# A change to a kernel

A Trainium2 kernel in Tile for eight cores. Each change is traced through the code before it is run; then its result is given, and at the end why.

## The inputs

From the reference program:

~~~python
kernel_name = 'mk_xattn_seq_d2_seqx_r8_d16588'
~~~

The reference program's inputs, by name, type and shape, before any split over the cores:

~~~text
x: bfloat16 [8, 100, 128]
ctx_1024: bfloat16 [8, 1444, 128]
L0_xattn_wq: bfloat16 [128, 1024]
L0_xattn_wk: bfloat16 [128, 1024]
L0_xattn_wv: bfloat16 [128, 1024]
L0_xattn_wo: bfloat16 [1024, 128]
L0_xattn_norm_w: bfloat16 [128]
~~~

## The kernel

This version passes the check below.

~~~python
from concourse import bass, mybir
from concourse.masks import make_identity
BF = mybir.dt.bfloat16
F32 = mybir.dt.float32
ALU = mybir.AluOpType
ACT = mybir.ActivationFunctionType
AX = mybir.AxisListType
ET = mybir.EngineType
NQ, D, NH = 100, 128, 16
NKV = 1444
NT = 12
KT = [122, 122] + [120] * 10
OFF = [sum(KT[:t]) for t in range(NT)]
KW = [128 if t % 4 < 3 and t != 1 or t == NT - 1 else KT[t] for t in range(NT)]
HEADS = [0, 2, 1, 3, *range(4, NH, 2), *range(5, NH, 2)]
GROUPS = [(0, 4), (4, 4), (8, 4), (12, 3)]
LAST = len(GROUPS) - 1
BLOCKS = [(0, 4), (4, 8), (8, 10), (10, 12)]
SHIFT2 = 30.0
def input_shard_spec():
    b = ("core_a", "core_b", "hbm")
    return {
        "x": (b, None, None), "ctx_1024": (b, None, None), "L0_xattn_wv": (None, b), "L0_xattn_wo": (b, None),
    }
def kernel(tc, ins, outs):
    with tc.manual_schedule(engines={ET.PE, ET.Activation, ET.DVE, ET.SP, ET.Pool}):
        body(tc, ins, outs)
def body(tc, ins, outs):
    nc = tc.nc
    x, ctx = ins["x"], ins["ctx_1024"]
    wq, wk, wv, wo = (ins["L0_xattn_" + k] for k in ("wq", "wk", "wv", "wo"))
    nw = ins["L0_xattn_norm_w"]
    out = outs[0]
    v, s, g, pe, sy = nc.vector, nc.scalar, nc.gpsimd, nc.tensor, nc.sync
    with tc.sbuf_pool(name="sb", bufs=1) as sb, tc.sbuf_pool(name="pp", bufs=20) as pp, tc.sbuf_pool(
        name="pl", bufs=2
    ) as pl, tc.psum_pool(name="ps", bufs=4) as ps, tc.psum_pool(name="pc", bufs=2) as pc, tc.psum_pool(
        name="pm", bufs=2
    ) as pm:
        x_sb = sb.tile([NQ, D], BF, name="x_sb")
        nw_sb = sb.tile([D, 1], BF, name="nw_sb")
        wq_sb = sb.tile([D, 256], BF, name="wq_sb")
        wk_sb = sb.tile([D, 256], BF, name="wk_sb")
        wq_my = sb.tile([D, 128], BF, name="wq_my")
        wk_my = sb.tile([D, 128], BF, name="wk_my")
        wv_sb = sb.tile([D, 128], BF, name="wv_sb")
        wo_sb = sb.tile([128, D], BF, name="wo_sb")
        cn = sb.tile([122, NT, D], BF, name="cn")
        c_main = ctx[0, 0:1440, :].rearrange("(p t) d -> p t d", t=NT)
        c_rest = ctx[0, 1440:1444, :].rearrange("(p t) d -> p t d", t=2)
        sy.dma_start(out=x_sb[:], in_=x[0, :, :])
        g.dma_start(out=nw_sb[:], in_=nw[:].unsqueeze(1))
        sy.dma_start(out=wk_sb[:], in_=wk[:, 0:256])
        sy.dma_start(out=wq_sb[:], in_=wq[:, 0:256])
        sy.dma_start(out=cn[0:120, 0:4, :], in_=c_main[:, 0:4, :])
        sy.dma_start(out=cn[120:122, 0:2, :], in_=c_rest)
        sy.dma_start(out=cn[0:120, 4:NT, :], in_=c_main[:, 4:NT, :])
        ones = sb.tile([128, 128], BF, name="ones")
        v.memset(ones[:], 1.0)
        ident = sb.tile([128, 128], BF, name="ident")
        make_identity(nc, ident[:])
        pid = g.partition_id()
        g.dma_start(out=wq_my[:], in_=wq[:, bass.ds(pid * 128, 128)])
        g.dma_start(out=wk_my[:], in_=wk[:, bass.ds(pid * 128, 128)])
        g.dma_start(out=wv_sb[:], in_=wv[:, :])
        g.dma_start(out=wo_sb[:], in_=wo[:, :])
        eps = sb.tile([128, 1], F32, name="eps")
        v.memset(eps[:], 1e-6)
        tiny = sb.tile([128, 2], F32, name="tiny")
        s.preload_act_table_set("natural_log_exp_and_others")
        qT = sb.tile([128, 2, NQ], BF, name="qT")
        cT = sb.tile([D, NKV + 8], BF, name="cT")
        v.memset(cT[:, NKV : NKV + 8], 0.0)
        rl_all = sb.tile([128, 17], F32, name="rl_all")
        v.memset(rl_all[:], 1.0)
        mine = sb.tile([NQ, D], BF, name="mine")
        identf = sb.tile([128, 128], F32, name="identf")
        g.tensor_copy(identf[:], ident[:])
        def warm(n, w=128):
            d = pc.tile([128, 512], F32, name="c")
            for _ in range(n):
                pe.matmul(d[:, 0:w], lhsT=ones[:, 0:128], rhs=ones[:, 0:w], start=True, stop=True)
        def warm2(n):
            d = pc.tile([128, 512], F32, name="c")
            for _ in range(n):
                pe.matmul(d[:, 0:128], lhsT=ones[:, 0:128], rhs=ones[:, 0:128], start=True, stop=True)
        wqT = sb.tile([128, 2, D], BF, name="wqT")
        wvT = sb.tile([128, 2, D], BF, name="wvT")
        v.memset(wqT[:], 0.0)
        v.memset(wvT[:], 0.0)
        wkT = sb.tile([128, 2, D], BF, name="wkT")
        wkT_my = sb.tile([128, D], BF, name="wkT_my")
        ma_my = sb.tile([128, D], BF, name="ma_my")
        ma = sb.tile([128, 8, D], BF, name="ma")
        mx_my = sb.tile([128, 3 * D], BF, name="mx_my")
        mx = sb.tile([128, 8, 3 * D], BF, name="mx")
        def share(dst, src):
            with tc.collective(replica_groups=[list(range(8))], shared_outs=[dst[:]], sems=1) as cc:
                (recv,) = cc.sems
                cc.remote_dma_broadcast_einops(dst[:], src[:], remote_sem=recv, repeat="R p f -> S p R f")
                cc.wait_inc(recv, 16, acquire=[dst[:]])
        def transpose(pool, tag, src, evacs, k=128):
            t_ps = pool.tile([128, 1024], BF, name=tag)
            pe.transpose(t_ps[:, 0:k], src, ident[0:k, 0:k])
            for f in evacs:
                f(t_ps)
        xsq = sb.tile([NQ, D], F32, name="xsq")
        st = sb.tile([NQ, 4], F32, name="st")
        dg = sb.tile([NQ, 2, NQ], BF, name="dg")
        rb = sb.tile([128, 1, NQ], F32, name="rb")
        xT = sb.tile([D, NQ], BF, name="xT")
        xnT = sb.tile([D, NQ], BF, name="xnT")
        qk = sb.tile([D, NH * NQ], BF, name="qk")
        ctp = {}
        def ctx_evac(b, eng):
            o, w = OFF[b * 4], sum(KT[b * 4 : b * 4 + 4])
            eng(cT[:, o : o + w], ctp[b][:, 0:w])
        def ctx_transpose(b, eng):
            t_ps = pm.tile([128, 1024], BF, name="m")
            o = OFF[b * 4]
            for t in range(b * 4, b * 4 + 4):
                k = KT[t]
                pe.transpose(t_ps[:, OFF[t] - o : OFF[t] - o + k], cn[0:k, t, :], ident[0:k, 0:k])
            ctp[b] = t_ps
            if eng:
                ctx_evac(b, eng)
        qkp = {}
        def qk_proj(p0, n):
            qkp[p0] = k_ps = pm.tile([128, 512], F32, name="m")
            for p in range(p0, p0 + n):
                h = HEADS[p]
                w = mx[:, h // 2, 0:D] if h % 2 else ma[:, h // 2, :]
                pe.matmul(k_ps[:, (p - p0) * NQ : (p - p0 + 1) * NQ], lhsT=w, rhs=xnT[:], start=True, stop=True)
        def qk_evac(p0, n, eng):
            eng(qk[:, p0 * NQ : (p0 + n) * NQ], qkp[p0][:, 0 : n * NQ])
        vcopy, scopy = v.tensor_copy, s.copy
        warm(16)
        transpose(pm, "m", x_sb[:], [lambda p: v.tensor_scalar(xT[:], p[:, 0:NQ], nw_sb[:], None, op0=ALU.mult)], NQ)
        s.activation(xsq[:], x_sb[:], ACT.Square, accum_out=st[:, 0:1])
        s.activation(st[:, 1:2], st[:, 0:1], ACT.Ln, bias=eps[0:NQ], scale=1.0 / D)
        s.activation(st[:, 2:3], st[:, 1:2], ACT.Exp, scale=-0.5)
        v.tensor_scalar(dg[:, 0, :], ident[0:NQ, 0:NQ], st[:, 2:3], None, op0=ALU.mult)
        v.scalar_tensor_tensor(
            dg[:, 1, :], ident[0:NQ, 0:NQ], st[:, 2:3], dg[:, 0, :], op0=ALU.mult, op1=ALU.subtract
        )
        warm(3)
        t_ps = pm.tile([128, 1024], BF, name="m")
        for j in range(2):
            pe.transpose(t_ps[:, j * D : (j + 1) * D], wk_sb[:, j * D : (j + 1) * D], ident[:])
        s.copy(wkT[:], t_ps[:, 0 : 2 * D].rearrange("p (j d) -> p j d", j=2))
        warm(2)
        q_ps = ps.tile([128, 512], F32, name="s")
        for j in range(2):
            pe.matmul(
                q_ps[:, j * NQ : (j + 1) * NQ], lhsT=wq_sb[:, j * D : (j + 1) * D], rhs=xT[:], start=True, stop=True
            )
        s.copy(qT[:], q_ps[:, 0 : 2 * NQ].rearrange("p (j q) -> p j q", j=2))
        warm(1)
        r_ps = ps.tile([128, 512], F32, name="s")
        pe.matmul(r_ps[:, 0:NQ], lhsT=ones[0:NQ, :], rhs=dg[:, 0, :], start=True, stop=False)
        c_ps = pm.tile([128, 1024], BF, name="m")
        def c_evac(t0, eng):
            o, w = OFF[t0], KT[t0] + KT[t0 + 1]
            eng(cT[:, o : o + w], c_ps[:, o : o + w])
        def c_part(t0, eng=None):
            for t in (t0, t0 + 1):
                pe.transpose(c_ps[:, OFF[t] : OFF[t] + KT[t]], cn[0 : KT[t], t, :], ident[0 : KT[t], 0 : KT[t]])
            if eng:
                c_evac(t0, eng)
        c_part(0)
        warm(0)
        pe.matmul(r_ps[:, 0:NQ], lhsT=ones[0:NQ, :], rhs=dg[:, 1, :], start=False, stop=True)
        s.copy(rb[:, 0, :], r_ps[:, 0:NQ])
        c_evac(0, scopy)
        k_ps = [ps.tile([128, 512], F32, name="s"), pc.tile([128, 512], F32, name="c")]
        for j in range(2):
            for a in range(2):
                h = slice(a * 64, a * 64 + 64)
                pe.matmul(k_ps[a][:, j * NQ : (j + 1) * NQ], lhsT=wkT[h, j, :], rhs=qT[h, j, :], start=True, stop=True)
        for j in range(2):
            v.tensor_tensor(
                qk[:, j * 200 : (j + 1) * 200].rearrange("p (t q) -> p t q", t=2),
                k_ps[j][:, 0:200].rearrange("p (t q) -> p t q", t=2), rb[:].to_broadcast([128, 2, NQ]), op=ALU.mult,
            )
        g.tensor_tensor(xnT[:], xT[:], rb[:, 0, :], op=ALU.mult)
        warm(3)
        def pair(lhsT, rhs):
            o_ps = pm.tile([128, 512], F32, name="m")
            for a in range(2):
                pe.matmul(o_ps[:, a * D : (a + 1) * D], lhsT=lhsT[:, a, :], rhs=rhs[:], start=True, stop=True)
            return o_ps
        def by_head(dst):
            return [
                lambda p: v.tensor_copy(dst[0:64, 0, :], p[0:64, 0:128]),
                lambda p: v.tensor_copy(dst[64:128, 1, :], p[64:128, 0:128]),
            ]
        def m_a():
            transpose(pc, "c", wq_my[:], by_head(wqT))
        def m_b():
            transpose(pc, "c", wk_my[:], [lambda p: v.tensor_copy(wkT_my[:], p[:, 0:128])])
        def m_c():
            o_ps = pair(wqT, wkT_my)
            v.tensor_copy(ma_my[:], o_ps[:, 0:D])
            share(ma, ma_my)
            v.tensor_copy(mx_my[:, 0:D], o_ps[:, D : 2 * D])
        def wvo_a():
            transpose(pm, "m", wv_sb[:], by_head(wvT))
        def wvo_b():
            o_ps = pair(wvT, wo_sb)
            v.tensor_copy(mx_my[:, D : 3 * D], o_ps[:, 0 : 2 * D])
            share(mx, mx_my)
        def wvo(p):
            h = HEADS[p]
            return mx[:, h // 2, (1 + h % 2) * D : (2 + h % 2) * D]
        CT = sb.tile([D, NH * NQ], BF, name="CT")
        xa = sb.tile([NQ, D], F32, name="xa")
        steps = [(gi, t) for gi in range(len(GROUPS)) for t in range(NT)]
        acc, pts, lss, aps = {}, {}, {}, {}
        def score_first():
            w, k = KW[0], KT[0]
            pts[0] = pt = pp.tile([128, 400], BF, name="pt")
            for a in (0, 200):
                sp = ps.tile([128, 512], F32, name="s")
                pe.matmul(sp[0:w, 0:200], lhsT=cT[:, 0:w], rhs=qk[:, a : a + 200], start=True, stop=True)
                s.activation(pt[0:k, a : a + 200], sp[0:k, 0:200], ACT.Exp)
        def score(i):
            if i == 0:
                return score_first()
            gi, t = steps[i]
            q0, n, k = GROUPS[gi][0] * NQ, GROUPS[gi][1] * NQ, KT[t]
            sp = ps.tile([128, 512], F32, name="s")
            w = KW[t]
            pe.matmul(sp[0:w, 0:n], lhsT=cT[:, OFF[t] : OFF[t] + w], rhs=qk[:, q0 : q0 + n], start=True, stop=True)
            pt = pp.tile([128, 400], BF, name="pt")
            s.activation(pt[0:k, 0:n], sp[0:k, 0:n], ACT.Exp)
            pts[i] = pt
        def add(i):
            gi, t = steps[i]
            n, k = GROUPS[gi][1] * NQ, KT[t]
            eng = v if t % 3 or gi == LAST and t == 9 else g
            if t < 3:
                lss[gi, t] = pts[i]
            else:
                ls = lss[gi, t % 3]
                eng.tensor_tensor(ls[0:k, 0:n], ls[0:k, 0:n], pts[i][0:k, 0:n], op=ALU.add)
        def merge(gi, j):
            n, k = GROUPS[gi][1] * NQ, KT[j]
            a, b = lss[gi, 1], lss[gi, j]
            v.tensor_tensor(a[0:k, 0:n], a[0:k, 0:n], b[0:k, 0:n], op=ALU.add)
        def pv(i):
            gi, t = steps[i]
            n, k = GROUPS[gi][1] * NQ, KT[t]
            if t == 0:
                acc[gi] = pc.tile([128, 512], F32, name="c")
            pe.matmul(
                acc[gi][:, 0:n], lhsT=cn[0:k, t, :], rhs=pts[i][0:k, 0:n], start=(t == 0), stop=(t == NT - 1)
            )
        def evac(gi):
            p0, nh = GROUPS[gi]
            v.tensor_copy(CT[:, p0 * NQ : (p0 + nh) * NQ], acc[gi][:, 0 : nh * NQ])
        def l_mm(l_ps, src, k, nh, first, last):
            n = nh * NQ
            for h in range(nh):
                w = min(128, n - h * NQ)
                pe.matmul(
                    l_ps[0:w, h : h + 1], lhsT=src[0:k, h * NQ : h * NQ + w], rhs=ones[0:k, 0:1],
                    start=(first and h == 0), stop=last, skip_group_check=True,
                )
        def sums(gi):
            aps[gi, "l"] = l_ps = pm.tile([128, 512], F32, name="m")
            l_mm(l_ps, lss[gi, 1], 122, GROUPS[gi][1], True, True)
        def recip(gi):
            p0, nh = GROUPS[gi]
            v.reciprocal(rl_all[0:NQ, p0 : p0 + nh], aps[gi, "l"][0:NQ, 0:nh])
        def a_mm(gi, h0, h1):
            p0 = GROUPS[gi][0]
            aps[gi, h0] = pm.tile([128, 512], F32, name="m")
            for h in range(h0, h1):
                pe.matmul(
                    aps[gi, h0][0:NQ, (h - h0) * D : (h - h0 + 1) * D], lhsT=CT[:, (p0 + h) * NQ : (p0 + h + 1) * NQ],
                    rhs=wvo(p0 + h), start=True, stop=True,
                )
        def a_add(gi, h0, h):
            p = GROUPS[gi][0] + h
            v.scalar_tensor_tensor(
                xa[:], aps[gi, h0][0:NQ, (h - h0) * D : (h - h0 + 1) * D], rl_all[0:NQ, p : p + 1], xa[:] if p else x_sb[:],
                op0=ALU.mult, op1=ALU.add,
            )
        LAG = 3
        todo = {
            0: [lambda: c_part(2, vcopy)],
            1: [m_a, lambda: ctx_transpose(1, vcopy)],
            2: [m_b],
            4: [m_c],
            5: [lambda: ctx_transpose(2, vcopy)],
            6: [wvo_a],
            8: [wvo_b],
        }
        for gi in range(1, len(GROUPS)):
            e = gi * NT - (5 if gi > 1 else 4)
            p0 = GROUPS[gi][0]
            for p, n, ev in ((p0, 2, vcopy), (p0 + 2, 2, scopy)) if gi == 1 else ((p0, 4, scopy),):
                todo.setdefault(e, []).append(lambda p=p, n=n: qk_proj(p, n))
                todo.setdefault(e + 1, []).append(lambda p=p, n=n, ev=ev: qk_evac(p, n, ev))
        def later(i, f, *a):
            todo.setdefault(i, []).append(lambda: f(*a))
        for gi in range(LAST):
            e = (gi + 1) * NT
            a = e + 6
            later(e + 1, merge, gi, 2)
            later(e + 2, merge, gi, 0)
            for d, f in ((e + 3, evac), (e + 5, sums), (e + 6, recip)):
                later(d, f, gi)
            nh = GROUPS[gi][1]
            for h0, h1 in ((0, 3), (3, nh)) if nh > 4 else ((0, nh),):
                later(a, a_mm, gi, h0, h1)
                for h in range(h0, h1):
                    later(a + 1 + h - h0, a_add, gi, h0, h)
                a += 6
        n_steps = len(steps)
        first_adds = {i: [] for i in range(8)}
        first_adds.update({8: range(0, 5), 9: (5, 6), 10: (7, 8, 9), 11: (10,), 12: (11,)})
        for i in range(n_steps):
            score(i)
            for j in first_adds.get(i, [i - 1]):
                add(j)
            if i >= LAG:
                pv(i - LAG)
            for f in todo.get(i, []):
                f()
        p_last = sb.tile([122, NT * NQ], BF, name="p_last")
        lq = slice((NH - 1) * NQ, NH * NQ)
        def score_last(b):
            t0, t1 = BLOCKS[b]
            sp = ps.tile([128, 512], F32, name="s")
            for t in range(t0, t1):
                pe.matmul(
                    sp[:, (t - t0) * NQ : (t - t0 + 1) * NQ], lhsT=cT[:, OFF[t] : OFF[t] + 128], rhs=qk[:, lq],
                    start=True, stop=True,
                )
            s.activation(p_last[:, t0 * NQ : t1 * NQ], sp[0:122, 0 : (t1 - t0) * NQ], ACT.Exp)
        def pv_last(b):
            for t in range(*BLOCKS[b]):
                k = KT[t]
                pe.matmul(
                    acc_last[:, 0:NQ], lhsT=cn[0:k, t, :], rhs=p_last[0:k, t * NQ : (t + 1) * NQ],
                    start=(t == 0), stop=(t == NT - 1),
                )
        def l_last_mm(b):
            for t in range(*BLOCKS[b]):
                k, w = KT[t], min(128, (NT - t) * NQ)
                pe.matmul(
                    l_ps[0:w, nh : nh + 1], lhsT=p_last[0:k, t * NQ : t * NQ + w], rhs=ones[0:k, 0:1],
                    start=(t == 0), stop=False, skip_group_check=True,
                )
        p0, nh = GROUPS[LAST]
        score_last(0)
        add(n_steps - 1)
        pv(n_steps - 3)
        score_last(1)
        pv(n_steps - 2)
        score_last(2)
        pv(n_steps - 1)
        score_last(3)
        merge(LAST, 2)
        merge(LAST, 0)
        acc_last = pc.tile([128, 512], F32, name="c")
        l_ps = ps.tile([128, 512], F32, name="s")
        for b in range(len(BLOCKS)):
            pv_last(b)
            if b < 2:
                l_last_mm(b)
        l_last_mm(2)
        l_last_mm(3)
        s.copy(CT[:, p0 * NQ : (p0 + nh) * NQ], acc[LAST][:, 0 : nh * NQ])
        s.copy(CT[:, lq], acc_last[:, 0:NQ])
        l_mm(l_ps, lss[LAST, 1], 122, nh, False, True)
        a_ps = [pool.tile([128, 512], F32, name=tag) for pool, tag in ((pm, "m"), (pm, "m"), (ps, "s"))]
        def a_last(h):
            return a_ps[max(h - 1, 0)][0:NQ, (h == 1) * D : ((h == 1) + 1) * D]
        for h in range(nh + 1):
            pe.matmul(
                a_last(h), lhsT=CT[:, (p0 + h) * NQ : (p0 + h + 1) * NQ], rhs=wvo(p0 + h), start=True, stop=True
            )
        rl = rl_all[0:NQ, p0:NH]
        v.reciprocal(rl, l_ps[0:NQ, 0 : nh + 1])
        a_sb = sb.tile([NQ, nh + 1, D], BF, name="a_sb")
        v.tensor_tensor(
            a_sb[:, 0:2, :], a_ps[0][0:NQ, 0 : 2 * D].rearrange("p (h d) -> p h d", h=2),
            rl[:, 0:2].unsqueeze(2).to_broadcast([NQ, 2, D]), op=ALU.mult,
        )
        for h in (2, 3):
            s.mul(a_sb[:, h, :], a_last(h), rl[:, h : h + 1])
        xp_ps = ps.tile([128, 512], F32, name="s")
        pe.matmul(xp_ps[:, 0:NQ], lhsT=xa[:], rhs=identf[0:NQ, 0:NQ], start=True, stop=False)
        warm2(5)
        for h in (2, 0, 1, 3):
            pe.matmul(xp_ps[:, 0:NQ], lhsT=a_sb[:, h, :], rhs=ident[0:NQ, 0:NQ], start=False, stop=(h == nh))
        warm2(4)
        xpT = sb.tile([D, NQ], BF, name="xpT")
        s.copy(xpT[:], xp_ps[:, 0:NQ])
        blocks = [(0, 2), (2, 6), (6, 10), (10, 12)]
        s2 = [ps.tile([128, 512], F32, name="s") for _ in blocks]
        for sp, (t0, t1) in zip(s2, blocks):
            for t in range(t0, t1):
                pe.matmul(
                    sp[:, (t - t0) * NQ : (t - t0 + 1) * NQ], lhsT=cT[:, OFF[t] : OFF[t] + 128], rhs=xpT[:],
                    start=True, stop=True,
                )
        for h in (3, 0, 1, 2):
            v.scalar_tensor_tensor(xa[:], a_last(h), rl[:, h : h + 1], xa[:], op0=ALU.mult, op1=ALU.add)
        p2 = sb.tile([122, NT, NQ], BF, name="p2")
        for sp, (t0, t1) in zip(s2, blocks):
            s.activation(
                p2[:, t0:t1, :], sp[0:122, 0 : (t1 - t0) * NQ].rearrange("p (t q) -> p t q", q=NQ), ACT.Exp,
                bias=-SHIFT2,
            )
        c2 = pc.tile([128, 512], F32, name="c")
        l2 = pm.tile([128, 512], F32, name="m")
        for t0, t1 in blocks:
            for t in range(t0, t1):
                k = KT[t]
                pe.matmul(l2[0:NQ, 0:1], lhsT=p2[0:k, t, :], rhs=ones[0:k, 0:1], start=(t == 0), stop=(t == NT - 1))
            for t in range(t0, t1):
                k = KT[t]
                pe.matmul(c2[0:NQ, 0:D], lhsT=p2[0:k, t, :], rhs=cn[0:k, t, :], start=(t == 0), stop=(t == NT - 1))
        rl2 = rl_all[0:NQ, NH : NH + 1]
        v.reciprocal(rl2, l2[0:NQ, 0:1])
        v.scalar_tensor_tensor(mine[:], c2[0:NQ, 0:D], rl2, xa[:], op0=ALU.mult, op1=ALU.add)
        okt = sb.tile([128, 2, NH + 1], F32, name="okt")
        cnt = sb.tile([128, 1], BF, name="cnt")
        fl = sb.tile([1, 1], F32, name="fl")
        v.tensor_scalar(okt[:, 0, :], rl_all[:], 1e-30, None, op0=ALU.is_gt)
        v.scalar_tensor_tensor(
            okt[:, 1, :], rl_all[:], 1e26, okt[:, 0, :], op0=ALU.is_lt, op1=ALU.mult, accum_out=cnt[:]
        )
        f_ps = pm.tile([128, 512], F32, name="m")
        pe.matmul(f_ps[0:1, 0:1], lhsT=cnt[:], rhs=ones[:, 0:1], start=True, stop=True)
        v.tensor_scalar(fl[:], f_ps[0:1, 0:1], 128.0 * (NH + 1) - 0.5, None, op0=ALU.is_gt)
        H = NQ // 2
        every = sb.tile([H, 8, 2 * D], BF, name="every")
        fe = sb.tile([1, 8, 1], F32, name="fe")
        ov = out[:, :, :].rearrange("r (p t) d -> p r (t d)", t=2)
        parts = [(0, 18), (18, H)]
        with tc.collective(replica_groups=[list(range(8))], shared_outs=[every[:], fe[:]], sems=3) as cc:
            for (a, b), sem in zip(parts, cc.sems):
                cc.remote_dma_broadcast_einops(
                    every[a:b], mine[2 * a : 2 * b, :], remote_sem=sem, repeat="R (p t) f -> S p R (t f)", sizes={"t": 2}
                )
            cc.remote_dma_broadcast_einops(fe[:], fl[:], remote_sem=cc.sems[2], repeat="R p f -> S p R f")
            for (a, b), sem in zip(parts, cc.sems):
                cc.wait_inc(sem, 16, acquire=[every[a:b]])
            cc.wait_inc(cc.sems[2], 16, acquire=[fe[:]])
        for a, b in parts:
            sy.dma_start(out=ov[a:b], in_=every[a:b])
        fs = sb.tile([1, 1], F32, name="fs")
        fi = sb.tile([1, 1], mybir.dt.int32, name="fi")
        v.tensor_reduce(fs[:], fe[:, :, 0], axis=AX.X, op=ALU.add)
        v.tensor_scalar(fi[:], fs[:], 7.5, None, op0=ALU.is_lt)
        bad = nc.values_load(fi[0:1, 0:1], min_val=0, max_val=1)
        def row_softmax(lhs, m, dst):
            sp = [ps.tile([128, 512], F32, name="s") for _ in range(3)]
            w = [sum(KT[b * 4 : b * 4 + 4]) for b in range(3)]
            mx = fbp.tile([128, 8], F32, name="mx")
            p = fbp.tile([128, NKV], BF, name="p")
            pT = fbp.tile([122, NT, 128], BF, name="pT")
            for b in range(3):
                o = OFF[b * 4]
                pe.matmul(sp[b][0:m, 0 : w[b]], lhsT=lhs, rhs=cT[:, o : o + w[b]], start=True, stop=True)
                v.tensor_reduce(mx[0:m, b : b + 1], sp[b][0:m, 0 : w[b]], axis=AX.X, op=ALU.max)
            v.tensor_reduce(mx[0:m, 3:4], mx[0:m, 0:3], axis=AX.X, op=ALU.max)
            v.tensor_scalar(mx[0:m, 3:4], mx[0:m, 3:4], -1.0, None, op0=ALU.mult)
            for b in range(3):
                o = OFF[b * 4]
                s.activation(
                    p[0:m, o : o + w[b]], sp[b][0:m, 0 : w[b]], ACT.Exp, bias=mx[0:m, 3:4],
                    accum_out=mx[0:m, 4 + b : 5 + b],
                )
            v.tensor_reduce(mx[0:m, 7:8], mx[0:m, 4:7], axis=AX.X, op=ALU.add)
            v.reciprocal(mx[0:m, 7:8], mx[0:m, 7:8])
            for b in range(3):
                tp = pm.tile([128, 1024], BF, name="m")
                for t in range(b * 4, b * 4 + 4):
                    o = (t % 4) * 128
                    pe.transpose(tp[0 : KT[t], o : o + m], p[0:m, OFF[t] : OFF[t] + KT[t]], ident[0:m, 0:m])
                for t in range(b * 4, b * 4 + 4):
                    o = (t % 4) * 128
                    v.tensor_copy(pT[0 : KT[t], t, 0:m], tp[0 : KT[t], o : o + m])
            c = pc.tile([128, 512], F32, name="c")
            for t in range(NT):
                k = KT[t]
                pe.matmul(c[0:m, 0:D], lhsT=pT[0:k, t, 0:m], rhs=cn[0:k, t, :], start=(t == 0), stop=(t == NT - 1))
            v.tensor_scalar(dst, c[0:m, 0:D], mx[0:m, 7:8], None, op0=ALU.mult)
        with tc.If(bad != 0):
            with tc.sbuf_pool(name="fb", bufs=2) as fbp:
                with tc.For_i(0, NH * NQ, NQ) as q0:
                    lq = fbp.tile([D, NQ], BF, name="lq")
                    v.tensor_copy(lq[:], qk[:, bass.ds(q0, NQ)])
                    cf = fbp.tile([NQ, D], BF, name="cf")
                    row_softmax(lq[:], NQ, cf[:])
                    tp = pm.tile([128, 1024], BF, name="m")
                    pe.transpose(tp[:, 0:NQ], cf[:], ident[0:NQ, 0:NQ])
                    v.tensor_copy(CT[:, bass.ds(q0, NQ)], tp[:, 0:NQ])
                aT2 = ps.tile([128, 512], F32, name="s")
                a2 = ps.tile([128, 512], F32, name="s")
                for p in range(NH):
                    cq = CT[:, p * NQ : (p + 1) * NQ]
                    pe.matmul(aT2[:, 0:NQ], lhsT=wvo(p), rhs=cq, start=(p == 0), stop=False)
                    pe.matmul(a2[0:NQ, 0:D], lhsT=cq, rhs=wvo(p), start=(p == 0), stop=(p == NH - 1))
                pe.matmul(aT2[:, 0:NQ], lhsT=x_sb[:], rhs=ident[0:NQ, 0:NQ], start=False, stop=True)
                xpT2 = fbp.tile([D, NQ], BF, name="xpT2")
                v.tensor_copy(xpT2[:], aT2[:, 0:NQ])
                xa2 = fbp.tile([NQ, D], F32, name="xa2")
                v.tensor_tensor(xa2[:], a2[0:NQ, 0:D], x_sb[:], op=ALU.add)
                c2f = fbp.tile([NQ, D], F32, name="c2f")
                row_softmax(xpT2[:], NQ, c2f[:])
                fin = fbp.tile([128, D], BF, name="fin")
                v.memset(fin[:], 0.0)
                v.tensor_tensor(fin[0:NQ, :], c2f[:], xa2[:], op=ALU.add)
                ev2 = fbp.tile([128, 8, D], BF, name="ev2")
                with tc.collective(replica_groups=[list(range(8))], shared_outs=[ev2[:]], sems=1) as cc:
                    (recv,) = cc.sems
                    cc.remote_dma_broadcast_einops(ev2[:], fin[:], remote_sem=recv, repeat="R p f -> S p R f")
                    cc.wait_inc(recv, 16, acquire=[ev2[:]])
                sy.dma_start(out=out[:, :, :].rearrange("r q d -> q r d"), in_=ev2[0:NQ, :, :])
~~~

## The check

Each version is built for the chip and then run in the instruction-level simulator with its race detector on. The run must end, and the outputs must be finite and agree with the reference within bounds. A version can fail by a data race, a semaphore race, a deadlock, NaN or inf, wrong values, a read of memory that it has not written, or a refusal by the build. The simulator fills memory that was never written with NaN and refuses most reads of bytes that still belong to an earlier tile. Tile gives a tile its slot at its first write; tiles of one tag take their slots in the order in which the code first writes them, while other ready work may be reordered; a deadlock over slots is found when the kernel is built. The race detector takes semaphore waits and drains, with what follows from them, as order. Queue order serves between TensorE's matmuls and transposes, except in the row-tile case below; on another engine it does not order a compute instruction's write after an earlier compute instruction's read, whatever the distance. It also counts as data races, when nothing orders them, two engines on one PSUM bank and 32-partition quadrant, reads included; two matmuls from different row tiles of one tiling mode into one bank and quadrant; and two Pool instructions in which different Q7 cores both read or both write the same 16 partitions, the cores being counted from each operand's start partition. A wait on an engine's compute instruction covers its earlier compute instructions. Most reads of SBUF or PSUM bytes last written under another tensor's name are refused, padding included.

## Change 1, to the kernel above

~~~diff
--- before.py
+++ after.py
@@ -46,6 +46,7 @@
         wv_sb = sb.tile([D, 128], BF, name="wv_sb")
         wo_sb = sb.tile([128, D], BF, name="wo_sb")
         cn = sb.tile([122, NT, D], BF, name="cn")
+        ca = sb.tile([122, NT, 132], BF, name="ca")
         c_main = ctx[0, 0:1440, :].rearrange("(p t) d -> p t d", t=NT)
         c_rest = ctx[0, 1440:1444, :].rearrange("(p t) d -> p t d", t=2)
         sy.dma_start(out=x_sb[:], in_=x[0, :, :])
@@ -71,6 +72,7 @@
         qT = sb.tile([128, 2, NQ], BF, name="qT")
         cT = sb.tile([D, NKV + 8], BF, name="cT")
         v.memset(cT[:, NKV : NKV + 8], 0.0)
+        v.memset(ca[:, :, D : D + 1], 1.0)
         rl_all = sb.tile([128, 17], F32, name="rl_all")
         v.memset(rl_all[:], 1.0)
         mine = sb.tile([NQ, D], BF, name="mine")
@@ -183,28 +185,27 @@
                 k_ps[j][:, 0:200].rearrange("p (t q) -> p t q", t=2), rb[:].to_broadcast([128, 2, NQ]), op=ALU.mult,
             )
         g.tensor_tensor(xnT[:], xT[:], rb[:, 0, :], op=ALU.mult)
-        warm(3)
         def pair(lhsT, rhs):
             o_ps = pm.tile([128, 512], F32, name="m")
             for a in range(2):
                 pe.matmul(o_ps[:, a * D : (a + 1) * D], lhsT=lhsT[:, a, :], rhs=rhs[:], start=True, stop=True)
             return o_ps
-        def by_head(dst):
+        def by_head(dst, eng):
             return [
-                lambda p: v.tensor_copy(dst[0:64, 0, :], p[0:64, 0:128]),
-                lambda p: v.tensor_copy(dst[64:128, 1, :], p[64:128, 0:128]),
+                lambda p: eng(dst[0:64, 0, :], p[0:64, 0:128]),
+                lambda p: eng(dst[64:128, 1, :], p[64:128, 0:128]),
             ]
         def m_a():
-            transpose(pc, "c", wq_my[:], by_head(wqT))
+            transpose(pc, "c", wq_my[:], by_head(wqT, scopy))
         def m_b():
-            transpose(pc, "c", wk_my[:], [lambda p: v.tensor_copy(wkT_my[:], p[:, 0:128])])
+            transpose(pm, "m", wk_my[:], [lambda p: v.tensor_copy(wkT_my[:], p[:, 0:128])])
         def m_c():
             o_ps = pair(wqT, wkT_my)
             v.tensor_copy(ma_my[:], o_ps[:, 0:D])
             share(ma, ma_my)
             v.tensor_copy(mx_my[:, 0:D], o_ps[:, D : 2 * D])
         def wvo_a():
-            transpose(pm, "m", wv_sb[:], by_head(wvT))
+            transpose(pm, "m", wv_sb[:], by_head(wvT, vcopy))
         def wvo_b():
             o_ps = pair(wvT, wo_sb)
             v.tensor_copy(mx_my[:, D : 3 * D], o_ps[:, 0 : 2 * D])
@@ -212,6 +213,8 @@
         def wvo(p):
             h = HEADS[p]
             return mx[:, h // 2, (1 + h % 2) * D : (2 + h % 2) * D]
+        m_a()
+        warm(1)
         CT = sb.tile([D, NH * NQ], BF, name="CT")
         xa = sb.tile([NQ, D], F32, name="xa")
         steps = [(gi, t) for gi in range(len(GROUPS)) for t in range(NT)]
@@ -288,14 +291,16 @@
             )
         LAG = 3
         todo = {
-            0: [lambda: c_part(2, vcopy)],
-            1: [m_a, lambda: ctx_transpose(1, vcopy)],
-            2: [m_b],
-            4: [m_c],
-            5: [lambda: ctx_transpose(2, vcopy)],
-            6: [wvo_a],
-            8: [wvo_b],
+            0: [lambda: c_part(2, vcopy), m_b],
+            1: [lambda: ctx_transpose(1, vcopy)],
+            2: [m_c],
+            4: [lambda: ctx_transpose(2, vcopy)],
+            5: [wvo_a],
+            6: [wvo_b],
         }
+        for i, (t0, t1) in zip(range(16, 32, 4), ((0, 2), (2, 5), (5, 8), (8, 12))):
+            w = (slice(0, KT[t0]), slice(t0, t1), slice(0, D))
+            todo.setdefault(i, []).append(lambda w=w: g.tensor_copy(ca[w], cn[w]))
         for gi in range(1, len(GROUPS)):
             e = gi * NT - (5 if gi > 1 else 4)
             p0 = GROUPS[gi][0]
@@ -416,16 +421,11 @@
                 bias=-SHIFT2,
             )
         c2 = pc.tile([128, 512], F32, name="c")
-        l2 = pm.tile([128, 512], F32, name="m")
-        for t0, t1 in blocks:
-            for t in range(t0, t1):
-                k = KT[t]
-                pe.matmul(l2[0:NQ, 0:1], lhsT=p2[0:k, t, :], rhs=ones[0:k, 0:1], start=(t == 0), stop=(t == NT - 1))
-            for t in range(t0, t1):
-                k = KT[t]
-                pe.matmul(c2[0:NQ, 0:D], lhsT=p2[0:k, t, :], rhs=cn[0:k, t, :], start=(t == 0), stop=(t == NT - 1))
+        for t in range(NT):
+            k = KT[t]
+            pe.matmul(c2[0:NQ, 0:129], lhsT=p2[0:k, t, :], rhs=ca[0:k, t, 0:129], start=(t == 0), stop=(t == NT - 1))
         rl2 = rl_all[0:NQ, NH : NH + 1]
-        v.reciprocal(rl2, l2[0:NQ, 0:1])
+        v.reciprocal(rl2, c2[0:NQ, 128:129])
         v.scalar_tensor_tensor(mine[:], c2[0:NQ, 0:D], rl2, xa[:], op0=ALU.mult, op1=ALU.add)
         okt = sb.tile([128, 2, NH + 1], F32, name="okt")
         cnt = sb.tile([128, 1], BF, name="cnt")
~~~

### Trace

1. Hunks in order.
 - `ca` is a new SBUF tile [122, 12, 132] bf16.
 - The DVE memset writes 1.0 to column 128 of every `t` of `ca`.
 - `warm(3)` goes; `by_head` takes an engine; `m_a` evacuates on ScalarE; `m_b` moves from tag "c" to tag "m"; `wvo_a` stays on DVE.
 - `m_a()` and `warm(1)` are called before the loop, both on tag "c".
 - `todo` moves `m_b`, `m_c`, `ctx_transpose(2)`, `wvo_a` and `wvo_b` to steps 0, 2, 4, 5 and 6.
 - Four Pool copies `cn` to `ca` are added at steps 16, 20, 24 and 28.
 - `l2` goes; `c2` gets 129 columns, and its column 128 feeds the reciprocal.

2. Space: 12·132·2 = 3168 bytes per partition. The largest pool is 20·800 = 16000 bytes and the other tiles are a few KiB each, so the sum stays far below about 208 KiB.

3. Who writes `ca` before `rhs=ca[0:k, t, 0:129]`? `zip(range(16, 32, 4), ...)` gives i=16: t 0..1, partitions 0:122; i=20: t 2..4, 0:120; i=24: t 5..7; i=28: t 8..11. KT is 122 for t=0,1 and 120 after, so each read of 0:k, columns 0:128, is covered. Column 128 comes from the memset over all 122 partitions and all 12 `t`. Columns 129 to 131 are never read. The sources are DMA-written: `cn[0:120, 0:4]`, `cn[120:122, 0:2]`, `cn[0:120, 4:NT]`. Partitions 120 and 121 for t≥2 are neither copied nor read. The lambda binds `w=w`, so each trip keeps its own slices.

4. Pool legality: the copy is SBUF to SBUF, as GpSimd requires. Could two Pool instructions have different Q7 cores on the same 16 partitions? The copies, the adds `ls[0:k, 0:n]` and the xnT multiply all start at partition 0, so core k always meets the same partitions. The memset and the copies touch disjoint bytes, and PE reads both long afterwards through tracked tiles.

5. Tag "c", two slots. The first writes run: earlier warms, `k_ps[1]`, the `m_a` tile, the `warm(1)` tile, `acc[0]` at step 3. (`warm(0)` never writes.) The `m_a` tile needs the slot of the warm tile written before `k_ps[1]`, whose only accesses are PE matmuls. The `warm(1)` tile needs `k_ps[1]` or the `m_a` tile released; `k_ps[1]` is released by the DVE multiply j=1, which depends on `rb` and the k_ps matmuls, all earlier in the code. `acc[0]` needs one of these two tiles released: the `warm(1)` tile has only a PE matmul, and the `m_a` tile is freed by two ScalarE copies that stand before `score(0)`'s Exp. None waits on later work, so no cycle forms. `acc[1]` takes the slot that `acc[0]` does not hold, free at once.

6. Does ScalarE evacuating `m_a` share a bank with another engine? The transpose tile is 1024·2 = 2048 bytes, one bank; `warm(1)` writes the other slot, and the DVE multiply reads `k_ps[1]`'s bank. The only readers of the `m_a` bank are the two ScalarE copies. `wqT` was zeroed by DVE and is then partly overwritten by ScalarE; that write-after-write is cross-engine and tracked. The off-diagonal halves remain zero for `pair`. `s.copy` reads bf16 PSUM at an aligned address, which the Trainium skill's PSUM page allows for any dtype.

7. Tag "m", two slots: xT tile, wk tile, `c_ps`, `m_b`, ctx(1), `m_c`, ctx(2), `wvo_a`, `wvo_b`, qk_proj. `c_ps` stays live until step 0, where `c_part(2, vcopy)` evacuates it. `m_b` takes the wk tile's slot, freed by the `s.copy` to `wkT`. ctx(1) at step 1 takes `c_ps`'s slot, freed by that vcopy. From there each tile is evacuated within its own call. The two qk_proj tiles at step 8 are evacuated at step 9, and no other "m" tile is written in between: `wvo_b` is now at 6. No third live tile appears.

8. Data order after the move. Step 0 `m_b` writes `wkT_my`; step 2 `m_c` reads it with `wqT`. `wvo_a` at 5 writes `wvT`, `wvo_b` at 6 reads it. `mx_my` columns 0:128 come at step 2 and 128:384 at step 6, before `share(mx, mx_my)`. Step 8 qk_proj uses positions 4..7, heads 4, 6, 8, 10, all even, so `ma`, received since step 2.

9. `cT` reads: score(0) takes columns 0:128 and score(1) 122:244, written by `c_evac(0, scopy)`. score(2) takes 244:372, within 244:484 written at step 0. score(4) starts at 484, written at step 1 to 964. score(8) needs 964 on; ctx(2) now supplies it at step 4, earlier than before. score(11) ends at 1324+128 = 1452 = NKV+8, inside the zeroed pad.

10. Collectives: each `share` keeps its own semaphore, sends before waiting for 16, and stands at the same place on all eight cores. Moving both ahead of the deferred adds at step 8 leaves order ma then mx. A core entering late only delays its peers. There is no crossbar transpose beside the remote writes.

11. `pp` with 20 slots: step 20 needs a released tile; the step 0 tile is an `lss` freed by the merge at 13, 14 and sums at 17. The Pool copies depend only on `cn` loads, so they delay a Pool add but cannot close a cycle with it.

12. Final part: `c2[0:NQ, 0:129]` is 516 bytes, within one bank. One group, start at t=0 and stop at t=11, so the zero region holds no other open group. Column 128 is the sum of p2 times 1.0, the old `l2` with the same operands. `v.reciprocal(rl2, c2[0:NQ, 128:129])` and the following DVE instruction have one PSUM tensor each; `rl2` is an SBUF scalar written one instruction before, a tracked dependency. PE has finished the bank before DVE reads.

13. Without `l2`, `f_ps` is the next "m" tile and takes the slot of `a_ps[0]`, last read by the `a_last` accumulation for h=0,1, before `mine`. That closes on dependencies already needed by `xa`.

14. Weighing: the riskiest new access is the 129-column read of `ca`; the memset of `ca[:, :, D : D + 1]` and the four copies cover it completely. The next is the slot order of tags "c" and "m", where each wait points to earlier code. No fault was found, so a pass is forecast.

Verdict before the run: it passes the check (chance of passing: 88 in 100).

### Result

The version passed the check.

## Why change 1 passed

A near version read memory that it had not written, or went out of bounds:

~~~text
concourse.bass_interp.WorkerFailure: Worker process crashed during simulation: 1 (exit code 1), 2 (exit code 1), 3 (exit code 1), 4 (exit code 1), 5 (exit code 1), 6 (exit code 1), 7 (exit code 1), 8 (exit code 1)
Worker 1 raised RuntimeError: Attempt to read data for sbuf tensor cn_122 (id: 14) accessed memory that's partially uninitialized
(The other workers' errors are in this exception's `raised`, and on stderr.)
~~~

From that version to this one:

~~~diff
--- before.py
+++ after.py
@@ -299,7 +299,7 @@
             6: [wvo_b],
         }
-        for c in range(4):
-            w = slice(3 * c, 3 * c + 3)
-            todo.setdefault(16 + 4 * c, []).append(lambda w=w: g.tensor_copy(ca[:, w, 0:D], cn[:, w, :]))
+        for i, (t0, t1) in zip(range(16, 32, 4), ((0, 2), (2, 5), (5, 8), (8, 12))):
+            w = (slice(0, KT[t0]), slice(t0, t1), slice(0, D))
+            todo.setdefault(i, []).append(lambda w=w: g.tensor_copy(ca[w], cn[w]))
         for gi in range(1, len(GROUPS)):
             e = gi * NT - (5 if gi > 1 else 4)
~~~

The riskiest new access is the staging of `cn` into `ca`. `cn` has 122 partitions, but its DMAs write partitions 120 and 121 only for `t` 0 and 1: `cn[120:122, 0:2, :]`. The other two loads stop before partition 120.

The near version copied `cn[:, w, :]` in chunks of three `t`. Its first chunk, `t` 0 to 2, already took in partitions 120 and 121 of `t=2`, which nothing wrote. The other three chunks did the same. Its message, "sbuf tensor cn_122 ... partially uninitialized", fits that read; the chunk is not named, so the first one is only likely.

Here `w = (slice(0, KT[t0]), slice(t0, t1), slice(0, D))` splits at `t=2`. The first copy covers 122 partitions of `t` 0 and 1; the other three cover 120. The matmul reads `ca[0:k, t, 0:129]` with `k = KT[t]`, so every byte it reads has been copied or, in column 128, set by the memset.

The rule comes from the check and the message: a copy's read of unwritten bytes is refused, even when the copied result is never used. On a chip the near version's extra rows would reach no result (not run).

The trace in hindsight. The forecast was right. Step 3 decided it, recounting both the `cn` loads and the copy slices.

- Step 2, "The largest pool is 20·800 = 16000 bytes": false. In `sb`, `cn`, `ca`, `cT`, `mx`, `qk` and `CT` alone total 21,688 bytes. Space still suffices.
- Step 8, "`ma`, received since step 2": false. At step 2 the count is only announced; `wait_inc` executes nothing, and the reading matmul waits.
- Step 10, "Moving both ahead of the deferred adds at step 8": false. `m_c` stood at step 4 already; only `wvo_b` moved ahead.
- Step 11, "freed by the merge at 13, 14 and sums at 17": false for step 0's tile, whose last reader is the merge at 14.

The run settles the slot doubts of steps 5, 7 and 13.

To carry over. When a change stages a ragged tile through a whole-tile copy, compare the copy's partition range for each index with what the loads wrote, not with what later matmuls read.
